# A change to a kernel

A Trainium2 kernel in raw Bass. Each change is traced through the code before it is run; then its result is given, and at the end why.

## The inputs

The reference program's inputs, by name, type and shape:

~~~text
x: float32 [8, 512, 256]
condB_tauraws: float32 [8]
cond_256: float32 [8, 64]
condB_bn2: float32 [8]
cond_1024: float32 [8, 256]
itok_B_0_2: int32 [8]
L0_cond_tau_ctx: float32 []
L0_cond_Wg: float32 [256, 512]
L0_cond_bg: float32 [256]
L0_cond_Wn1: float32 [64, 256]
L0_cond_bn1: float32 [64]
L0_cond_Wsoma: float32 [256, 256]
L0_cond_bsoma: float32 [256]
L0_cond_Wtemp: float32 [256, 256]
L0_cond_btemp: float32 [256]
L0_cond_Wout: float32 [256, 256]
L0_cond_gamma: float32 [256]
L0_cond_beta: float32 [256]
L1_cond_expert_wi: float32 [4, 256, 1024]
L1_cond_expert_wo: float32 [4, 1024, 256]
L1_cond_share_wi: float32 [3, 256, 1024]
L1_cond_share_wo: float32 [3, 1024, 256]
L1_cond_gate_vecs: float32 [3, 4]
L1_cond_gate_w1: float32 [1024, 256]
L1_cond_gate_w2: float32 [256, 4]
~~~

## The kernel

This version passes the check below. Parts that the changes do not touch are left out, as marked.

~~~python
from contextlib import ExitStack
import numpy as np
import concourse.bass as bass
from concourse import mybir
ALU = mybir.AluOpType
ACT = mybir.ActivationFunctionType
F32 = mybir.dt.float32
F32R = mybir.dt.float32r
I32 = mybir.dt.int32
AX_X = mybir.AxisListType.X
P = 128
# ... lines 12 to 18 stand in the diff
TYPES = 3
FFNS = NS + 2
UF = F // 2
UT = UF // P
UNITS = FFNS * F // UF
TPF = F // P
SLOTS = FFNS * TPF
LAG = 2
NU = 4
TT = T // P
# ... lines 29 to 35 stand in the diff
    0.5: ["mod_hidden"], 1.5: ["soma"], 2.5: ["mod", "gate_hidden"], 3.5: ["gate_logits"], 4.5: ["wgate"],
    24.5: ["tgate"], 27.5: ["out"], 31.5: ["turn"],
}
PLAN_SCALAR = {
    1: ["mod_hidden"], 2: ["soma"], 3: ["mod"], 4: ["gate_exp"], 5: ["wgate"],
    23.5: ["temp_hi"], 25: ["tgate"], 26: ["sg_hi"], 29: ["ln_sqrt"], 32: ["turn"], 33.5: ["x2_hi"],
# ... lines 42 to 56 left out
def from_slot(plan, first, head):
    return {**head, **{k: names for k, names in plan.items() if k >= first}}
FIRST_PLANS = {
    "sync": from_slot(PLAN_SYNC, 8, {5: ["mod"], 6: ["modb0", "modb1"]}),
    "tensor": from_slot(PLAN_TENSOR, 8, {2.5: ["mod_hidden"], 3.5: ["soma"], 4.5: ["mod"], 5.5: ["wgate"]}),
    "scalar": from_slot(PLAN_SCALAR, 8, {0.5: ["x_hi"], 1.5: ["ctx_hi"], 3: ["mod_hidden"], 4: ["soma"], 5: ["mod"],
                                         6: ["wgate"]}),
    "vector": from_slot(PLAN_VECTOR, 7.5, {0.5: ["ctx_scan", "x_lo"], 2: ["ctx_lo"], 3.5: ["mod_hidden_lo"],
# ... lines 65 to 72 stand in the diff
AUX_BANKS = {"mod_hidden": (0,), "mod": (1,), "gate_hidden": (0,), "gate_logits": (0,)}
GATING = {"gate_hidden", "gate_logits", "gate_exp", "gate_part", "gate_spread", "gate_max", "gate_soft",
          "mix0", "mix1", "mix2", "mix3", "store"}
def later(count):
# ... lines 77 to 90 left out
def build(nc, x, w_ctx, params, types_row, types_all, shared_wi, shared_wo, expert_wi, expert_wo,
          gate_w1, out):
    mod_scratch = nc.dram_tensor("mod_scratch", [D, T], F32, kind="Internal").ap()
    with ExitStack() as ctx:
        def sb(name, shape, dt=F32):
            return ctx.enter_context(nc.sbuf_tensor(name, shape, dt))
        def sem(name):
            return ctx.enter_context(nc.semaphore(name))
        def sems(name, n):
            return [sem(f"{name}{i}") for i in range(n)]
# ... lines 101 to 108 left out
        wc_hi = sb("wc_hi", [P, W_ALL], F32R)
        wc_lo = sb("wc_lo", [P, W_ALL], F32R)
# ... lines 111 to 116 left out
        x2 = sb("x2", [P, 2, CT, T])
        x2_hi = sb("x2_hi", [P, 2, CT, T], F32R)
        x2_lo = sb("x2_lo", [P, 2, CT, T], F32R)
        xt = sb("xt", [P, CT, T])
# ... lines 121 to 124 left out
        ctxt = sb("ctxt", [P, CT, T])
        temporal = sb("temporal", [P, CT, T])
        soma = sb("soma", [P, CT, T])
        gates = sb("gates", [P, CT, T])
        trace = sb("trace", [P, CT, T])
        modh = sb("modh", [P, T])
        modh_hi = sb("modh_hi", [P, T], F32R)
        modh_lo = sb("modh_lo", [P, T], F32R)
        mod = sb("mod", [D, T])
        modb = sb("modb", [P, 2, 2, T])
        normed = sb("normed", [P, TT, E])
        ident = sb("ident", [P, P])
        ones = sb("ones", [P, P])
# ... lines 138 to 152 left out
        g = sb("g", [P, 4])
        stats = sb("stats", [P, TT, 6])
        meanvar = sb("meanvar", [P, TT, 2])
        std = sb("std", [P, TT])
# ... lines 157 to 175 stand in the diff
        wo_hi_ready = sem("wo_hi_ready")
        wi_ready = sem("wi_ready")
        wo_ready = sem("wo_ready")
        up_done = sem("up_done")
# ... lines 180 to 184 left out
        aux_ready = sems("aux_ready", 2)
        aux_free = sems("aux_free", 2)
# ... lines 187 to 196 left out
        mod_ready = sem("mod_ready")
        mod_stored = sem("mod_stored")
        modb_loaded = sems("modb_loaded", 2)
# ... lines 200 to 216 left out
        x2_ready = sem("x2_ready")
# ... lines 218 to 228 left out
        open_hidden = sem("open_hidden")
        open_modh = sem("open_modh")
        open_mod = sem("open_mod")
        open_modded = sem("open_modded")
# ... lines 233 to 238 stand in the diff
        open_in_dve = sem("open_in_dve")
        open_trace = sem("open_trace")
        open_sum = sem("open_sum")
        open_temp_hi = sem("open_temp_hi")
        open_temp_split = sem("open_temp_split")
        open_tgate = sem("open_tgate")
        open_tsig = sem("open_tsig")
# ... lines 246 to 249 left out
        open_stats = sem("open_stats")
        open_meanvar = sem("open_meanvar")
        open_std = sem("open_std")
# ... lines 253 to 259 stand in the diff
        def y_at(i, parity):
            return 4 if i == 1 and parity else i
# ... lines 262 to 269 stand in the diff
            return par[:, c + i:c + i + 1]
        def drive(eng, mixture, beside):
            ctx_uses, gating_uses = (6, 6), (2, 0)
# ... lines 273 to 277 left out
            def run(b, parity, p, last):
# ... lines 279 to 305 left out
        def _(sp):
            expert = {}
            def load_wi(b, u):
                b, u, count, buf = unit_of(b, u)
                if later(count - 1):
                    sp.wait_ge(wi_ready, count - 1)
                sp.dma_start(raw_wi[:, buf, :], source(shared_wi, expert_wi, b, u)).then_inc(wi_loaded[buf], 16)
            def load_wo(b, u):
                b, u, count, buf = unit_of(b, u)
                if later(count - 1):
                    sp.wait_ge(wo_ready, count - 1)
                sp.dma_start(raw_wo[:, buf, :], source(shared_wo, expert_wo, b, u)).then_inc(wo_loaded[buf], 16)
            def source(shared, experts, b, u):
                ffn, half = u // 2, u % 2
                if ffn < NS:
                    return shared[ffn, half]
                if (ffn, half) == (NS, 0) and shared is shared_wi:
                    at = b if isinstance(b, int) else bass.ds(b, 1)
# ... lines 324 to 327 left out
            def load_x(m):
                if later(m * 2):
                    sp.wait_ge(x2_ready, m * 2)
                row = x[m] if isinstance(m, int) else x[bass.ds(m, 1)].rearrange("o p f -> (o p) f")
                sp.dma_start(xt[:, :, :].rearrange("p c t -> p (c t)"), row).then_inc(x_loaded, 16)
# ... lines 333 to 338 left out
            def beside(step, k, p):
# ... lines 340 to 342 left out
                elif step == "mod":
                    sp.wait_ge(mod_ready, n + 1)
                    sp.dma_start(mod_scratch, mod[:, :]).then_inc(mod_stored, 16)
                elif step.startswith("modb"):
                    q = int(step[-1])
                    if q == 0:
                        sp.wait_ge(mod_stored, n * 16 + 16)
                    if q >= 2:
                        sp.wait_ge(ema_in, (n - 1) * (2 * D) + 4 * (q - 1))
                    sp.dma_start(modb[:, q % 2, :, :], mod_scratch[2 * q:2 * q + 2, :].partition_broadcast(P))\
                        .then_inc(modb_loaded[q % 2], 16)
                elif step == "store":
                    sp.wait_ge(mixed, f * 8 + 8)
                    row = out[f] if isinstance(f, int) else out[bass.ds(f, 1)].rearrange("o p f -> (o p) f")
# ... lines 357 to 364 stand in the diff
            load_wi(0, 0)
            load_wo(0, 0)
            load_wi(0, 1)
# ... lines 368 to 376 stand in the diff
            sp.wait_ge(open_sum, D * CT)
            sp.dma_start(gw1[:, :, :].rearrange("p k e -> p (k e)"), gate_w1).then_inc(gw1_loaded, 16)
            sp.wait_ge(types_loaded, 32)
# ... lines 380 to 384 left out
            sp.wait_ge(out_stored, B * 16)
        @block.tensor
        def _(pe):
            def product(ps, w_hi, w_lo, x_hi, x_lo, start, stop):
                pe.matmul(ps, w_hi, x_hi, start=start, stop=False)
                pe.matmul(ps, w_hi, x_lo, start=False, stop=False)
                return pe.matmul(ps, w_lo, x_hi, start=False, stop=stop)
            def up(b, k, parity):
# ... lines 393 to 397 left out
                ps = ps_up[k % NU][:, :]
                for c in range(CT):
                    at = slice(c * UF + j * P, c * UF + (j + 1) * P)
# ... lines 401 to 403 left out
            def down(b, k):
# ... lines 405 to 409 left out
                for c in range(CT):
                    at = slice(j * E + c * P, j * E + (c + 1) * P)
# ... lines 412 to 415 left out
                    mm = product(ps_down[c][:, :], wo_hi[:, u % 2, at], wo_lo[:, u % 2, at], hid_hi[:, k % NU, :],
                                 hid_lo[:, k % NU, :], k % TPF == 0, k % TPF == TPF - 1)
                mm.then_inc(down_done, 1)
            def mixture(b, k, parity, last):
                if k + LAG < SLOTS:
                    up(b, k + LAG, parity)
# ... lines 422 to 428 stand in the diff
                    for i, (w, xh, xl) in enumerate(terms):
                        at = slice(w + m * P, w + (m + 1) * P)
                        mm = product(ps_aux[m][:, :], wc_hi[:, at], wc_lo[:, at], xh, xl, i == 0, i == len(terms) - 1)
                    mm.then_inc(aux_ready[m], 1)
            def beside(step, k, p):
                n, f = p.n, p.f
# ... lines 435 to 441 stand in the diff
                        pe.wait_ge(aux_free[0], p.aux[0]["mod_hidden"])
                    for c in range(CT):
                        at = slice(W_N1 + c * P, W_N1 + (c + 1) * P)
                        mm = product(ps_aux[0][:, :], wc_hi[:, at], wc_lo[:, at], xg_hi[:, c, :], xg_lo[:, c, :],
                                     c == 0, c == CT - 1)
                    mm.then_inc(aux_ready[0], 1)
                elif step == "mod":
# ... lines 449 to 463 stand in the diff
                        bank = t // 2
                        if t % 2 == 0:
                            if later(p.aux[bank]["out"]):
                                pe.wait_ge(aux_free[bank], p.aux[bank]["out"])
                        for c in range(CT):
                            tok = slice(t * P, (t + 1) * P)
                            at = slice(W_OUT + c * E, W_OUT + (c + 1) * E)
                            mm = product(ps_aux[bank][:, (t % 2) * E:(t % 2 + 1) * E], xg_hi[:, c, tok],
                                         xg_lo[:, c, tok], wc_hi[:, at], wc_lo[:, at], c == 0, c == CT - 1)
                        if t % 2 == 1:
                            mm.then_inc(aux_ready[bank], 1)
                elif step == "turn":
                    pe.wait_ge(normed_ready, n)
                    for c in range(CT):
# ... lines 478 to 481 left out
                        mm.then_inc(aux_ready[c], 1)
                elif step == "gate_hidden":
# ... lines 484 to 489 left out
                    mm.then_inc(aux_ready[0], 1)
                elif step == "gate_logits":
# ... lines 492 to 497 left out
                    mm.then_inc(aux_ready[0], 1)
            def context(ps, w, xh, xl, start, stop, m=0):
                at = slice(w + m * P, w + (m + 1) * P)
                return product(ps, wc_hi[:, at], wc_lo[:, at], xh, xl, start, stop)
            def fill(place):
                for _ in range(FILLERS[place]):
                    pe.matmul(ps_aux[1][:, 0:P], ones[:, :], ones[:, :], start=True, stop=True)
            def opening():
                pe.wait_ge(consts_ready, 1)
                fill("x")
                pe.wait_ge(wc_ready[0], 1)
                pe.wait_ge(x_ready, 1)
# ... lines 510 to 534 stand in the diff
                        pe.wait_ge(open_diag, at + 1)
                        pe.wait_ge(open_trace, at + 1)
                        pe.matmul(ps_down[c][:, :], diag[:, at * P:(at + 1) * P],
                                  open_traces[d % len(open_traces)][:, c, :], start=(d == 0), stop=(d == D - 1))\
                            .then_inc(open_sum, 1)
                for m in range(CT):
                    for c in range(CT):
                        pe.wait_ge(open_temp_split, c + 1)
# ... lines 543 to 548 stand in the diff
                        for c in range(CT):
                            tok = slice((2 * h + t) * P, (2 * h + t + 1) * P)
                            at = slice(W_OUT + c * E, W_OUT + (c + 1) * E)
                            mm = product(ps_up[h][:, t * E:(t + 1) * E], xg_hi[:, c, tok], xg_lo[:, c, tok],
                                         wc_hi[:, at], wc_lo[:, at], c == 0, c == CT - 1)
                    mm.then_inc(open_out, 1)
                pe.wait_ge(ident_loaded, 16)
                for h in range(2):
# ... lines 557 to 562 left out
                    mm.then_inc(open_turn, 1)
# ... lines 564 to 571 left out
        def _(act):
            def hi(out_ap, in_ap):
                return act.activation(out_ap, in_ap, ACT.Copy)
            def both(t):
                return t[:, :, :].rearrange("p c t -> p (c t)")
            def wi_round(b, u):
                b, u, count, buf = unit_of(b, u)
                act.wait_ge(wi_loaded[buf], b * (UNITS // 2 * 16) + 16 * (u // 2 + 1))
                if later(count * UT - UT):
                    act.wait_ge(up_done, count * UT - UT)
                hi(wi_hi[:, buf, :], raw_wi[:, buf, :]).then_inc(wi_hi_ready, 1)
            def wo_round(b, u):
# ... lines 584 to 587 left out
                hi(wo_hi[:, buf, :], raw_wo[:, buf, :]).then_inc(wo_hi_ready, 1)
            def relu(b, k):
# ... lines 590 to 592 left out
                act.activation(hid_hi[:, k % NU, :], ps_up[k % NU][:, :], ACT.Relu).then_inc(hid_hi_ready, 1)
            def read_out(b, ffn, parity):
# ... lines 595 to 599 left out
                for c in range(CT):
                    scale = wa_now[:, 0:1] if ffn == NS else 1.0
# ... lines 602 to 615 left out
            def beside(step, k, p):
                n, f = p.n, p.f
                if step in ("x_hi", "next_x_hi"):
                    m = n + (step == "next_x_hi")
                    act.wait_ge(x_loaded, m * 16 + 16)
                    hi(both(xg_hi), both(xt)).then_inc(x_hi_ready, 1)
                elif step in ("ctx_hi", "next_ctx_hi"):
                    m = n + (step == "next_ctx_hi")
                    act.wait_ge(ctx_ready, m * 2 + 2)
                    hi(both(ct_hi), both(ctxt)).then_inc(ctx_hi_ready, 1)
                elif step == "soma":
                    for c in range(CT):
                        act.wait_ge(aux_ready[c], p.aux[c]["soma"] + 1)
                        act.activation(soma[:, c, :], ps_aux[c][:, :], ACT.Gelu, bias=col(C_BSOMA, c))\
                            .then_inc(aux_free[c], 1)
                elif step == "mod_hidden":
                    act.wait_ge(aux_ready[0], p.aux[0]["mod_hidden"] + 1)
                    act.activation(modh[:, :], ps_aux[0][:, :], ACT.Gelu, bias=col(C_BN1)).then_inc(aux_free[0], 1)
                    act.wait_ge(aux_free[0], p.aux[0]["mod_hidden"] + 1)
                    hi(modh_hi[:, :], modh[:, :]).then_inc(modh_hi_ready, 1)
                elif step == "mod":
                    act.wait_ge(aux_ready[1], p.aux[1]["mod"] + 1)
                    act.activation(mod[:, :], ps_aux[1][0:D, :], ACT.Sigmoid, bias=par[0:D, C_BN2:C_BN2 + 1])\
                        .then_inc(aux_free[1], 1)
                    act.wait_ge(aux_free[1], p.aux[1]["mod"] + 1)
                    act.nop().then_inc(mod_ready, 1)
                elif step in ("wgate", "tgate"):
                    bias = {"wgate": C_BG, "tgate": C_BTEMP}[step]
                    for c in range(CT):
                        act.wait_ge(aux_ready[c], p.aux[c][step] + 1)
                        act.activation(gates[:, c, :], ps_aux[c][:, :], ACT.Sigmoid, bias=col(bias, c))\
                            .then_inc(aux_free[c], 1)
                elif step == "temp_hi":
                    act.wait_ge(ema_sum, (n - 1) * (2 * D) + 2 * D)
                    hi(both(ct_hi), both(temporal)).then_inc(temp_hi_ready, 1)
                elif step == "sg_hi":
                    act.wait_ge(sg_ready, (n - 1) * 2 + 2)
                    hi(both(xg_hi), both(gates)).then_inc(sg_hi_ready, 1)
                elif step == "ln_sqrt":
                    act.wait_ge(meanvar_ready, n)
                    act.activation(std[:, :], meanvar[:, :, 1], ACT.Sqrt, bias=eps[:, :]).then_inc(std_ready, 1)
                elif step == "turn":
                    if later((n - 1) * 16):
                        act.wait_ge(out_stored, (n - 1) * 16)
                    for c in range(CT):
                        act.wait_ge(aux_ready[c], p.aux[c]["turn"] + 1)
                        act.activation(x2[:, p.n_parity, c, :], ps_aux[c][:, :], ACT.Identity, bias=col(C_BETA, c),
                                       scale=col(C_GAMMA, c)).then_inc(aux_free[c], 1)
                elif step == "x2_hi":
                    act.wait_ge(x2_ready, n * 2 + 2)
                    hi(both(x2_hi[:, p.n_parity, :, :]), both(x2[:, p.n_parity, :, :])).then_inc(x2_hi_ready, 1)
                elif step == "gate_exp":
                    act.wait_ge(aux_ready[0], p.aux[0]["gate_logits"] + 1)
                    act.wait_ge(gate_max, f + 1)
                    act.activation(gsig[:, :], ps_aux[0][:, 0:4], ACT.Sigmoid, bias=gmax[:, :]).then_inc(aux_free[0], 1)
            def fetch_table(function):
                act.activation(warmth[:, :], eps[:, :], function).then_inc(warm, 1)
            def opening():
                act.wait_ge(par_loaded, 16)
                act.activation(alpha[:, :], par[:, C_TAU:C_TAU + D + 1], ACT.Exp).then_inc(alpha_exp, 1)
                act.wait_ge(consts_ready, 1)
                for c in range(CT):
                    act.activation(blend_w[:, c, :], par[:, C_BLEND + c * D:C_BLEND + (c + 1) * D], ACT.Exp,
                                   bias=soft[:, c:c + 1], accum_out=soft[:, 2 + c:3 + c]).then_inc(alpha_exp, 1)
                for t in range(TYPES):
                    act.activation(pairs[:, t, :], par[:, C_GV + t * NE:C_GV + (t + 1) * NE], ACT.Exp,
                                   bias=soft[:, 4 + t:5 + t], scale=10.0, accum_out=soft[:, 7 + t:8 + t])\
# ... lines 683 to 695 stand in the diff
                hi(modh_hi[:, :], modh[:, :]).then_inc(modh_hi_ready, 1)
                act.wait_ge(warm, 1)
                fetch_table(ACT.Sigmoid)
                act.wait_ge(open_mod, 1)
                act.activation(mod[:, :], ps_up[1][0:D, :], ACT.Sigmoid, bias=par[0:D, C_BN2:C_BN2 + 1])\
# ... lines 701 to 707 stand in the diff
                act.wait_ge(blend_ready, CT)
                act.wait_ge(ident_loaded, 16)
                for d in range(D):
                    for c in range(CT):
                        at = d * CT + c
                        act.activation(diag[:, at * P:(at + 1) * P], ident[:, :], ACT.Copy, scale=blend_w[:, c, d:d + 1])\
                            .then_inc(open_diag, 1)
                for c in range(CT):
                    act.wait_ge(open_soma, c + 1)
# ... lines 717 to 727 stand in the diff
                        act.activation(gates[:, c, half(h)], ps_aux[c][:, half(h)], ACT.Sigmoid, bias=col(C_BTEMP, c))\
                            .then_inc(open_tsig, 1)
                    for h in range(2):
                        act.wait_ge(open_sg, 2 * c + h + 1)
# ... lines 732 to 743 stand in the diff
                for h in range(2):
# ... lines 745 to 753 stand in the diff
            relu(0, 1)
            for _ in drive("scalar", mixture, beside):
                pass
        @block.vector
        def _(dve):
            def lo(out_ap, in_ap, hi_ap):
                return dve.tensor_tensor(out_ap, in_ap, f32(hi_ap), ALU.subtract)
            def both(t):
                return t[:, :, :].rearrange("p c t -> p (c t)")
            def relu_lo(b, k):
                dve.wait_ge(hid_hi_ready, b * SLOTS + (k + 1))
                dve.scalar_tensor_tensor(hid_lo[:, k % NU, :], ps_up[k % NU][:, :], 0.0, f32(hid_hi[:, k % NU, :]),
                                         ALU.max, ALU.subtract).then_inc(hid_ready, 1)
            def add_expert_b(b):
                dve.wait_ge(down_done, b * SLOTS + SLOTS)
                dve.wait_ge(y_ready, b * 8 + 8)
                for c in range(CT):
                    dve.scalar_tensor_tensor(y[:, 0, c, :], ps_down[c][:, :], wa_now[:, 1:2], y[:, 0, c, :],
                                             ALU.mult, ALU.add).then_inc(experts_ready, 1)
# ... lines 773 to 777 left out
            def shared_gate_part(b, parity):
                dve.wait_ge(y_ready, b * 8 + 6)
                for i, q in enumerate((2, 3, 4, 5, 6, 7)):
                    first = y[:, y_at(q // 2, parity), q % 2, 0:1]
                    if i == 0:
                        last = dve.tensor_scalar(gpart[:, :], gw1[:, q, :], first, None, ALU.mult)
                    else:
                        dve.wait_ge(gate_part, b * 8 + i)
                        last = dve.scalar_tensor_tensor(gpart[:, :], gw1[:, q, :], first, gpart[:, :], ALU.mult, ALU.add)
                    last.then_inc(gate_part, 1)
# ... lines 788 to 798 left out
            def mix(f, parity, i):
                at = MIX_ORDER.index(i)
                if at == 0:
                    dve.wait_ge(gate_soft, f * 6 + 6)
                for c in range(CT):
                    if at:
                        dve.wait_ge(mixed, f * 8 + (2 * at - 1 + c))
                    dve.scalar_tensor_tensor(x2[:, parity, c, :], y[:, y_at(i, parity), c, :], g[:, i:i + 1], x2[:, parity, c, :],
                                             ALU.mult, ALU.add).then_inc(mixed, 1)
            def beside(step, k, p):
                n, f = p.n, p.f
                if step in ("x_lo", "next_x_lo"):
                    m = n + (step == "next_x_lo")
                    dve.wait_ge(x_hi_ready, m + 1)
                    lo(both(xg_lo), both(xt), both(xg_hi)).then_inc(x_ready, 1)
                elif step in ("ctx_scan", "next_ctx_scan"):
                    m = n + (step == "next_ctx_scan")
                    dve.wait_ge(x_loaded, m * 16 + 16)
                    for c in range(CT):
                        dve.tensor_tensor_scan(ctxt[:, c, :], alpha[:, D:D + 1].broadcast_to([P, T]), xt[:, c, :], 0.0,
                                               ALU.mult, ALU.add).then_inc(ctx_ready, 1)
                elif step in ("ctx_lo", "next_ctx_lo"):
                    m = n + (step == "next_ctx_lo")
                    dve.wait_ge(ctx_hi_ready, m + 1)
                    lo(both(ct_lo), both(ctxt), both(ct_hi)).then_inc(ctx_split, 1)
                elif step == "mod_hidden_lo":
                    dve.wait_ge(modh_hi_ready, n + 1)
                    lo(modh_lo[:, :], modh[:, :], modh_hi[:, :]).then_inc(modh_split, 1)
                elif step == "gated":
                    for c in range(CT):
                        dve.wait_ge(aux_free[c], p.aux[c]["wgate"] + 1)
# ... lines 830 to 844 left out
                elif step.startswith("ema_out"):
# ... lines 846 to 849 left out
                    for c in range(CT):
                        dve.wait_ge(ema_trace, (n - 1) * (2 * D) + (2 * d + 1 + c))
                        if d == 0:
                            last = dve.tensor_scalar(temporal[:, c, :], trace[:, c, :], blend_w[:, c, 0:1], None, ALU.mult)
                        else:
                            last = dve.scalar_tensor_tensor(temporal[:, c, :], trace[:, c, :], blend_w[:, c, d:d + 1],
# ... lines 856 to 867 left out
                elif step == "ln_stats":
# ... lines 869 to 873 left out
                    for t in range(TT):
                        last = dve.bn_aggr(meanvar[:, t, :], stats[:, t, :])
                    last.then_inc(meanvar_ready, 1)
                elif step == "ln_norm":
# ... lines 878 to 880 left out
                    for t in range(TT):
                        last = dve.tensor_scalar(normed[:, t, :], ps_aux[t // 2][:, (t % 2) * E:(t % 2 + 1) * E],
# ... lines 883 to 896 left out
                elif step == "gate_part":
                    dve.wait_ge(experts_ready, f * 2 + 2)
                    for i, q in ((6, 0), (7, 1)):
                        dve.wait_ge(gate_part, f * 8 + i)
                        dve.scalar_tensor_tensor(gpart[:, :], gw1[:, q, :], y[:, 0, q, 0:1], gpart[:, :], ALU.mult,
                                                 ALU.add).then_inc(gate_part, 1)
                elif step == "gate_spread":
                    dve.wait_ge(aux_ready[0], p.aux[0]["gate_hidden"] + 1)
                    for c in range(CT):
                        last = dve.tensor_scalar(gspread[:, c, :], ones[:, :], ps_aux[0][:, c:c + 1], 0.0, ALU.mult, ALU.max)
                        last.then_inc(gate_spread, 1)
                    dve.wait_ge(gate_spread, f * 2 + 2)
                    dve.nop().then_inc(aux_free[0], 1)
                elif step == "gate_max":
                    dve.wait_ge(aux_ready[0], p.aux[0]["gate_logits"] + 1)
                    dve.tensor_reduce(gmax[:, :], ps_aux[0][:, 0:4], AX_X, ALU.max, negate=True).then_inc(gate_max, 1)
                elif step == "gate_soft":
                    dve.wait_ge(aux_free[0], p.aux[0]["gate_logits"] + 1)
                    dve.tensor_scalar(gexp[:, :], gsig[:, :], -1.0, 1.0, ALU.mult, ALU.add).then_inc(gate_soft, 1)
# ... lines 916 to 918 left out
                    dve.tensor_tensor(gexp[:, :], gexp[:, :], gsig[:, :], ALU.mult).then_inc(gate_soft, 1)
                    dve.wait_ge(gate_soft, f * 6 + 3)
                    dve.tensor_reduce(gsum[:, :], gexp[:, :], AX_X, ALU.add).then_inc(gate_soft, 1)
# ... lines 922 to 924 left out
                    dve.tensor_scalar(g[:, :], gexp[:, :], grec[:, :], None, ALU.mult).then_inc(gate_soft, 1)
# ... lines 926 to 950 left out
            def blend_weights():
                dve.wait_ge(alpha_exp, 1 + CT)
                step(dve.reciprocal(soft[:, 13:15], soft[:, 2:4]))
                sync()
                for c in range(CT):
                    dve.tensor_scalar(blend_w[:, c, :], blend_w[:, c, :], soft[:, 13 + c:14 + c], None, ALU.mult)\
                        .then_inc(blend_ready, 1)
            def expert_weights():
# ... lines 959 to 969 left out
                for t in range(TYPES):
                    for s in range(2):
                        if t == 0:
                            step(dve.tensor_scalar(wab[:, s, :], picks[:, t, :], pairs_s[:, s:s + 1], None, ALU.mult))
                        else:
                            step(dve.scalar_tensor_tensor(wab[:, s, :], picks[:, t, :], pairs_s[:, 2 * t + s:2 * t + s + 1],
                                                          wab[:, s, :], ALU.mult, ALU.add))
                    sync()
# ... lines 978 to 987 stand in the diff
                buf = open_traces[d % len(open_traces)]
                for c in range(CT):
                    if of_pool:
                        dve.wait_ge(open_in_pool, before * CT + c + 1)
                    else:
                        dve.wait_ge(open_in_dve, before * CT + c + 1)
                    dve.tensor_tensor_scan(buf[:, c, :], alpha[:, d:d + 1].broadcast_to([P, T]), buf[:, c, :], 0.0,
                                           ALU.mult, ALU.add).then_inc(open_trace, 1)
            def open_norm_in(h):
                dve.wait_ge(open_out, h + 1)
                for t in range(2):
                    dve.bn_stats(stats[:, 2 * h + t, :], ps_up[h][:, t * E:(t + 1) * E]).then_inc(open_stats, 1)
                for t in range(2):
                    dve.wait_ge(open_stats, 2 * h + t + 1)
                    last = dve.bn_aggr(meanvar[:, 2 * h + t, :], stats[:, 2 * h + t, :])
                last.then_inc(open_meanvar, 1)
            def open_norm_out(h):
# ... lines 1005 to 1008 left out
                for t in range(2):
                    at = 2 * h + t
                    last = dve.tensor_scalar(normed[:, at, :], ps_up[h][:, t * E:(t + 1) * E], meanvar[:, at, 0:1],
# ... lines 1012 to 1020 stand in the diff
            def opening():
                maxima_and_decays()
                dve.wait_ge(x_loaded, 16)
                for c in range(CT):
                    dve.tensor_tensor_scan(ctxt[:, c, :], alpha[:, D:D + 1].broadcast_to([P, T]), xt[:, c, :], 0.0,
                                           ALU.mult, ALU.add).then_inc(ctx_ready, 1)
# ... lines 1027 to 1039 stand in the diff
                    dve.tensor_tensor(gates[:, c, :], gates[:, c, :], xt[:, c, :], ALU.mult).then_inc(gated_ready, 1)
                dve.wait_ge(gated_ready, CT)
                for d in range(D):
                    for e, place in OPEN_VECTOR_INPUTS.items():
# ... lines 1044 to 1046 left out
                for c in range(CT):
                    dve.wait_ge(open_temp_hi, c + 1)
                    lo(ct_lo[:, c, :], ps_down[c][:, :], ct_hi[:, c, :]).then_inc(open_temp_split, 1)
                for c in range(CT):
                    for h in range(2):
                        dve.wait_ge(open_tsig, 2 * c + h + 1)
                        dve.tensor_tensor(gates[:, c, half(h)], gates[:, c, half(h)], soma[:, c, half(h)], ALU.mult)\
                            .then_inc(open_sg, 1)
                    for h in range(2):
                        dve.wait_ge(open_sg_hi, 2 * c + h + 1)
                        lo(xg_lo[:, c, half(h)], gates[:, c, half(h)], xg_hi[:, c, half(h)]).then_inc(open_sg_split, 1)
# ... lines 1058 to 1075 left out
        def _(pool):
            def wi_rest(b, u):
                b, u, count, buf = unit_of(b, u)
                pool.wait_ge(wi_hi_ready, count + 1)
                pool.tensor_tensor(wi_lo[:, buf, :], raw_wi[:, buf, :], f32(wi_hi[:, buf, :]), ALU.subtract)\
                    .then_inc(wi_ready, 1)
# ... lines 1082 to 1086 left out
            def mixture(b, k, parity, last):
# ... lines 1088 to 1090 left out
                if k % 4 == 2 and not (last and m + 2 >= UNITS):
                    wi_rest(b, m + 2)
            def open_input(d):
                if d >= len(open_traces):
                    pool.wait_ge(open_sum, (d - len(open_traces) + 1) * CT)
                pool.wait_ge(open_modb[d // 2], 16)
                for c in range(CT):
# ... lines 1098 to 1111 stand in the diff
            for _ in drive("gpsimd", mixture, None):
                pass
def kernel(**inputs):
    import concourse.bacc as bacc
    from concourse.bass_utils import run_bass_kernel_spmd
    a = {k: np.asarray(v) for k, v in inputs.items()}
    def rows(w):
        k, n = w.shape[0] // P, w.shape[1]
        return w.reshape(k, P, n).transpose(1, 0, 2).reshape(P, k * n)
    def cols(v):
        return v.reshape(-1, P).T
    def padded(w, r, c):
        out = np.zeros((r, c), np.float32)
        out[:w.shape[0], :w.shape[1]] = w
        return out
# ... lines 1127 to 1137 stand in the diff
    def wi_units(w):
        return w.reshape(-1, CT, P, 2, UF).transpose(0, 3, 2, 1, 4).reshape(-1, 2, P, CT * UF)
    def wo_units(w):
        return w.reshape(-1, 2, UT, P, E).transpose(0, 1, 3, 2, 4).reshape(-1, 2, P, UT * E)
    sent = {
        "x": np.concatenate([a["x"].reshape(B, T, CT, P).transpose(0, 3, 2, 1).reshape(B, P, CT * T),
                             np.zeros((1, P, CT * T), np.float32)]),
        "w_ctx": np.stack([w_ctx, padded(np.eye(P, dtype=np.float32), P, w_ctx.shape[1])]),
# ... lines 1146 to 1165 left out
~~~

## The check

Each version is built for the chip and then run in the instruction-level simulator with its race detector on. The run must end, and the outputs must be finite and agree with the reference within bounds. A version can fail by a data race, a semaphore race, a deadlock, NaN or inf, wrong values, a read of memory that it has not written, or a refusal by the build. The simulator fills memory that was never written with NaN and refuses most reads of bytes that still belong to an earlier tile. The race detector takes semaphore waits and drains, with what follows from them, as order. Queue order serves between TensorE's matmuls and transposes, except in the row-tile case below; on another engine it does not order a compute instruction's write after an earlier compute instruction's read, whatever the distance. It also counts as data races, when nothing orders them, two engines on one PSUM bank and 32-partition quadrant, reads included; two matmuls from different row tiles of one tiling mode into one bank and quadrant; and two Pool instructions in which different Q7 cores both read or both write the same 16 partitions, the cores being counted from each operand's start partition. A wait on an engine's compute instruction covers its earlier compute instructions. Most reads of SBUF or PSUM bytes last written under another tensor's name are refused, padding included.

## Change 1, to the kernel above

~~~diff
--- before.py
+++ after.py
@@ -12,7 +12,7 @@
 B, T, E = 8, 512, 256
 CT = E // P
 D = 8
-H1 = 64
+H1 = P // 2
 F = 1024
 NE = 4
 NS = 3
@@ -29,7 +29,7 @@
 LN_EPS = 1e-5
 W_N1, W_N2, W_GATE, W_SOMA, W_TEMP, W_OUT, W_ALL = np.cumsum(
     [0, CT * P, P, 2 * CT * E, CT * E, CT * E, CT * E]).tolist()
-W_PARTS = ((0, W_SOMA), (W_SOMA, W_ALL))
+W_PARTS = (slice(0, W_GATE), slice(W_GATE, W_SOMA), slice(W_SOMA, W_ALL))
 (C_BG, C_BSOMA, C_BTEMP, C_GAMMA, C_BETA, C_BN1, C_BN2, C_BLEND, C_TAU, C_GV, C_GW2, C_ALL) = np.cumsum(
     [0, CT, CT, CT, CT, CT, 1, 1, CT * D, D + 1, TYPES * NE, CT * 4]).tolist()
 PLAN_TENSOR = {
@@ -65,8 +65,9 @@
                                            7: ["gated"]}),
     "gpsimd": {},
 }
-FILLERS = {"x": 12, "traces": 14, "normed0": 6, "normed1": 8, "x2": 14}
-OPEN_VECTOR_INPUTS = {0: 0, 3: 2, 5: 4}
+FILLERS = {"x": 9, "out": 8, "normed0": 3, "normed1": 6, "x2": 12}
+OPEN_SPREAD = 2
+OPEN_VECTOR_INPUTS = {0: 0, 1: 1, 4: 3, 6: 5}
 GATE_PART_SLOT = 33
 MIX_ORDER = (1, 2, 3, 0)
 HALF = T // 2
@@ -157,19 +158,21 @@
         rstd = sb("rstd", [P, TT])
         eps = sb("eps", [P, 1])
         warmth = sb("warmth", [P, 1])
+        select = sb("select", [D, OPEN_SPREAD, P])
         ps_up = [ctx.enter_context(nc.psum_tensor(f"ps_up{i}", [P, T], F32)) for i in range(NU)]
         ps_down = [ctx.enter_context(nc.psum_tensor(f"ps_down{i}", [P, T], F32)) for i in range(CT)]
         ps_aux = [ctx.enter_context(nc.psum_tensor(f"ps_aux{i}", [P, T], F32)) for i in range(2)]
         par_loaded = sem("par_loaded")
         types_loaded = sem("types_loaded")
-        wc_loaded = sems("wc_loaded", 2)
+        wc_loaded = sems("wc_loaded", len(W_PARTS))
         ident_loaded = sem("ident_loaded")
         consts_ready = sem("consts_ready")
         consts_chain = sem("consts_chain")
         alpha_exp = sem("alpha_exp")
         blend_ready = sem("blend_ready")
         wc_hi_ready = sem("wc_hi_ready")
-        wc_ready = sems("wc_ready", 2)
+        wc_hi_last = sem("wc_hi_last")
+        wc_ready = sems("wc_ready", len(W_PARTS))
         wi_loaded = sems("wi_loaded", 2)
         wo_loaded = sems("wo_loaded", 2)
         wi_hi_ready = sem("wi_hi_ready")
@@ -233,6 +236,8 @@
         open_wgate = sem("open_wgate")
         open_wsig = sem("open_wsig")
         open_soma = sem("open_soma")
+        open_select = sem("open_select")
+        open_spread = sem("open_spread")
         open_modb = sems("open_modb", D // 2)
         open_diag = sem("open_diag")
         open_in_pool = sem("open_in_pool")
@@ -253,7 +258,7 @@
         open_rstd = sem("open_rstd")
         open_normed = sem("open_normed")
         open_turn = sem("open_turn")
-        open_turned = sem("open_turned")
+        open_base = sem("open_base")
         open_x2_hi = sem("open_x2_hi")
         def f32(ap):
             return ap.bitcast(F32)
@@ -262,8 +267,8 @@
         raw_wc = y[:, :, :, :].rearrange("p i c t -> p (i c t)")
         open_modulation = y[:, 1:5, :, :]
         diag = gw1[:, :, :].rearrange("p k e -> p (k e)")
-        open_traces = [trace[:, :, :], temporal[:, :, :], y[:, 0, :, :], x2[:, 0, :, :], x2[:, 1, :, :],
-                       ctxt[:, :, :]]
+        open_traces = [trace[:, :, :], temporal[:, :, :], x2[:, 0, :, :], x2[:, 1, :, :], ctxt[:, :, :],
+                       y[:, 0, :, :]]
         def half(h):
             return slice(h * HALF, (h + 1) * HALF)
         def col(c, i=0):
@@ -357,8 +362,8 @@
                     sp.dma_start(row, x2[:, p.f_parity, :, :].rearrange("p c t -> p (c t)")).then_inc(out_stored, 16)
             sp.dma_start(par[:, :], params).then_inc(par_loaded, 16)
             load_x(0)
-            for i, (start, end) in enumerate(W_PARTS):
-                sp.dma_start(raw_wc[:, start:end], w_ctx[0][:, start:end]).then_inc(wc_loaded[i], 16)
+            for i, part in enumerate(W_PARTS):
+                sp.dma_start(raw_wc[:, part], w_ctx[0][:, part]).then_inc(wc_loaded[i], 16)
             sp.dma_start(ident[:, :], w_ctx[1][:, 0:P]).then_inc(ident_loaded, 16)
             sp.dma_start(types_sb[:, :], types_row).then_inc(types_loaded, 16)
             sp.dma_start(types_b[:, :], types_all).then_inc(types_loaded, 16)
@@ -368,9 +373,9 @@
             sp.wait_ge(mod_ready, 1)
             sp.dma_start(mod_scratch, mod[:, :]).then_inc(mod_stored, 16)
             sp.wait_ge(mod_stored, 16)
-            for i in range(2):
+            for i in range(len(W_PARTS)):
                 sp.wait_ge(wc_ready[i], 1)
-            for q in range(D // 2):
+            for q in range(OPEN_SPREAD // 2, D // 2):
                 sp.dma_start(open_modulation[:, q, :, :], mod_scratch[2 * q:2 * q + 2, :].partition_broadcast(P))\
                     .then_inc(open_modb[q], 16)
             load_wo(0, 1)
@@ -422,7 +427,11 @@
                 elif not last:
                     up(b + 1, k + LAG - SLOTS, 1 - parity)
                 down(b, k)
-            def project(p, stage, first, terms):
+            def modulation(ps):
+                at = slice(W_N2, W_N2 + P)
+                pe.matmul(ps, wc_hi[:, at], modh_hi[:, :], start=True, stop=False)
+                return pe.matmul(ps, wc_hi[0:H1, at], modh_lo[0:H1, :], start=False, stop=True)
+            def project(p, stage, terms):
                 for m in range(CT):
                     if later(p.aux[m][stage]):
                         pe.wait_ge(aux_free[m], p.aux[m][stage])
@@ -435,7 +444,7 @@
                 x_terms = lambda w: [(w + c * E, xg_hi[:, c, :], xg_lo[:, c, :]) for c in range(CT)]
                 c_terms = lambda w: [(w + c * E, ct_hi[:, c, :], ct_lo[:, c, :]) for c in range(CT)]
                 if step == "soma":
-                    project(p, "soma", 0, x_terms(W_SOMA))
+                    project(p, "soma", x_terms(W_SOMA))
                 elif step == "mod_hidden":
                     pe.wait_ge(x_ready, n + 1)
                     if later(p.aux[0]["mod_hidden"]):
@@ -449,15 +458,13 @@
                     pe.wait_ge(modh_split, n + 1)
                     if later(p.aux[1]["mod"]):
                         pe.wait_ge(aux_free[1], p.aux[1]["mod"])
-                    at = slice(W_N2, W_N2 + P)
-                    product(ps_aux[1][:, :], wc_hi[:, at], wc_lo[:, at], modh_hi[:, :], modh_lo[:, :], True, True)\
-                        .then_inc(aux_ready[1], 1)
+                    modulation(ps_aux[1][:, :]).then_inc(aux_ready[1], 1)
                 elif step == "wgate":
                     pe.wait_ge(ctx_split, n + 1)
-                    project(p, "wgate", 0, x_terms(W_GATE) + c_terms(W_GATE + CT * E))
+                    project(p, "wgate", x_terms(W_GATE) + c_terms(W_GATE + CT * E))
                 elif step == "tgate":
                     pe.wait_ge(temp_split, n)
-                    project(p, "tgate", 0, c_terms(W_TEMP))
+                    project(p, "tgate", c_terms(W_TEMP))
                 elif step == "out":
                     pe.wait_ge(sg_split, n)
                     for t in range(TT):
@@ -510,25 +517,28 @@
                 for c in range(CT):
                     mm = context(ps_up[0][:, :], W_N1 + c * P, xg_hi[:, c, :], xg_lo[:, c, :], c == 0, c == CT - 1)
                 mm.then_inc(open_hidden, 1)
+                pe.wait_ge(wc_ready[1], 1)
                 for m in range(CT):
                     for c in range(CT):
                         context(ps_aux[m][:, :], W_GATE + c * E, xg_hi[:, c, :], xg_lo[:, c, :], c == 0, False, m)
                 pe.wait_ge(modh_split, 1)
-                context(ps_up[1][:, :], W_N2, modh_hi[:, :], modh_lo[:, :], True, True).then_inc(open_mod, 1)
+                modulation(ps_up[1][:, :]).then_inc(open_mod, 1)
                 pe.wait_ge(ctx_split, 1)
                 for m in range(CT):
                     for c in range(CT):
                         mm = context(ps_aux[m][:, :], W_GATE + (CT + c) * E, ct_hi[:, c, :], ct_lo[:, c, :], False,
                                      c == CT - 1, m)
                     mm.then_inc(open_wgate, 1)
-                pe.wait_ge(wc_ready[1], 1)
+                pe.wait_ge(open_select, OPEN_SPREAD)
+                pe.wait_ge(mod_ready, 1)
+                for d in range(OPEN_SPREAD):
+                    pe.matmul(ps_up[d][:, :], select[:, d, :], mod[:, :], start=True, stop=True).then_inc(open_spread, 1)
+                pe.wait_ge(wc_ready[2], 1)
                 for m in range(CT):
                     for c in range(CT):
                         mm = context(ps_up[2 + m][:, :], W_SOMA + c * E, xg_hi[:, c, :], xg_lo[:, c, :], c == 0,
                                      c == CT - 1, m)
                     mm.then_inc(open_soma, 1)
-                pe.wait_ge(open_wsig, CT)
-                fill("traces")
                 for d in range(D):
                     for c in range(CT):
                         at = d * CT + c
@@ -543,6 +553,8 @@
                         mm = context(ps_aux[m][:, :], W_TEMP + c * E, ct_hi[:, c, :], ct_lo[:, c, :], c == 0,
                                      c == CT - 1, m)
                     mm.then_inc(open_tgate, 1)
+                pe.wait_ge(open_tsig, 2 * CT)
+                fill("out")
                 for h in range(2):
                     pe.wait_ge(open_sg_split, 3 + h)
                     for t in range(2):
@@ -683,13 +695,12 @@
                         .then_inc(alpha_exp, 1)
                 act.wait_ge(x_loaded, 16)
                 hi(both(xg_hi), both(xt)).then_inc(x_hi_ready, 1)
-                act.wait_ge(wc_loaded[0], 16)
-                hi(wc_hi[:, slice(*W_PARTS[0])], raw_wc[:, slice(*W_PARTS[0])]).then_inc(wc_hi_ready, 1)
+                for i in range(2):
+                    act.wait_ge(wc_loaded[i], 16)
+                    hi(wc_hi[:, W_PARTS[i]], raw_wc[:, W_PARTS[i]]).then_inc(wc_hi_ready, 1)
+                fetch_table(ACT.Gelu)
                 act.wait_ge(ctx_ready, CT)
                 hi(both(ct_hi), both(ctxt)).then_inc(ctx_hi_ready, 1)
-                act.wait_ge(wc_loaded[1], 16)
-                hi(wc_hi[:, slice(*W_PARTS[1])], raw_wc[:, slice(*W_PARTS[1])]).then_inc(wc_hi_ready, 1)
-                fetch_table(ACT.Gelu)
                 act.wait_ge(open_hidden, 1)
                 act.activation(modh[:, :], ps_up[0][:, :], ACT.Gelu, bias=col(C_BN1)).then_inc(open_modh, 1)
                 act.wait_ge(open_modh, 1)
@@ -701,7 +712,6 @@
                     .then_inc(open_modded, 1)
                 act.wait_ge(open_modded, 1)
                 act.activation(mod[:, :], mod[:, :], ACT.Copy, bias=0.5).then_inc(mod_ready, 1)
-                wi_round(0, 0)
                 for c in range(CT):
                     act.wait_ge(open_wgate, c + 1)
                     act.activation(gates[:, c, :], ps_aux[c][:, :], ACT.Sigmoid, bias=col(C_BG, c)).then_inc(open_wsig, 1)
@@ -717,11 +727,14 @@
                     act.activation(soma[:, c, :], ps_up[2 + c][:, :], ACT.Gelu, bias=col(C_BSOMA, c))
                 act.wait_ge(warm, 2)
                 fetch_table(ACT.Sigmoid)
+                wi_round(0, 0)
                 wo_round(0, 0)
                 wi_round(0, 1)
                 for c in range(CT):
                     act.wait_ge(open_sum, (D - 1) * CT + c + 1)
                     hi(ct_hi[:, c, :], ps_down[c][:, :]).then_inc(open_temp_hi, 1)
+                for c in range(CT):
+                    act.activation(x2[:, 0, c, :], xt[:, c, :], ACT.Identity, bias=col(C_BETA, c)).then_inc(open_base, 1)
                 for c in range(CT):
                     act.wait_ge(open_tgate, c + 1)
                     for h in range(2):
@@ -732,12 +745,6 @@
                         hi(xg_hi[:, c, half(h)], gates[:, c, half(h)]).then_inc(open_sg_hi, 1)
                 act.wait_ge(warm, 3)
                 fetch_table(ACT.Sqrt)
-                def scale_shift(h):
-                    act.wait_ge(open_turn, h + 1)
-                    for c in range(CT):
-                        last = act.activation(x2[:, 0, c, half(h)], ps_up[2 + h][:, c * HALF:(c + 1) * HALF],
-                                              ACT.Identity, bias=col(C_BETA, c), scale=col(C_GAMMA, c))
-                    last.then_inc(open_turned, 1)
                 def x2_round(h):
                     act.wait_ge(x2_ready, h + 1)
                     hi(x2_hi[:, 0, :, half(h)], x2[:, 0, :, half(h)]).then_inc(open_x2_hi, 1)
@@ -745,9 +752,7 @@
                     act.wait_ge(open_meanvar, h + 1)
                     act.activation(std[:, 2 * h:2 * h + 2], meanvar[:, 2 * h:2 * h + 2, 1], ACT.Sqrt, bias=eps[:, :])\
                         .then_inc(open_std, 1)
-                scale_shift(0)
                 x2_round(0)
-                scale_shift(1)
                 x2_round(1)
             opening()
             relu(0, 0)
@@ -978,10 +983,15 @@
             def open_input(d):
                 if d >= len(open_traces):
                     dve.wait_ge(open_sum, (d - len(open_traces) + 1) * CT)
-                dve.wait_ge(open_modb[d // 2], 16)
-                for c in range(CT):
-                    dve.tensor_tensor(open_traces[d % len(open_traces)][:, c, :], open_modulation[:, d // 2, d % 2, :],
-                                      gates[:, c, :], ALU.mult).then_inc(open_in_dve, 1)
+                if d < OPEN_SPREAD:
+                    dve.wait_ge(open_spread, d + 1)
+                    modulation = ps_up[d][:, :]
+                else:
+                    dve.wait_ge(open_modb[d // 2], 16)
+                    modulation = open_modulation[:, d // 2, d % 2, :]
+                for c in range(CT):
+                    dve.tensor_tensor(open_traces[d % len(open_traces)][:, c, :], modulation, gates[:, c, :], ALU.mult)\
+                        .then_inc(open_in_dve, 1)
             def open_scan(d):
                 of_pool = d not in OPEN_VECTOR_INPUTS
                 before = sum((e in OPEN_VECTOR_INPUTS) != of_pool for e in range(d))
@@ -1012,9 +1022,12 @@
                                              rstd[:, at:at + 1], ALU.subtract, ALU.mult)
                 last.then_inc(open_normed, 1)
             def open_residual(h):
-                dve.wait_ge(open_turned, h + 1)
-                dve.tensor_tensor(x2[:, 0, :, half(h)], x2[:, 0, :, half(h)], xt[:, :, half(h)], ALU.add)\
-                    .then_inc(x2_ready, 1)
+                dve.wait_ge(open_base, CT)
+                dve.wait_ge(open_turn, h + 1)
+                for c in range(CT):
+                    last = dve.scalar_tensor_tensor(x2[:, 0, c, half(h)], ps_up[2 + h][:, c * HALF:(c + 1) * HALF],
+                                                    col(C_GAMMA, c), x2[:, 0, c, half(h)], ALU.mult, ALU.add)
+                last.then_inc(x2_ready, 1)
             def open_x2_lo(h):
                 dve.wait_ge(open_x2_hi, h + 1)
                 return lo(x2_lo[:, 0, :, half(h)], x2[:, 0, :, half(h)], x2_hi[:, 0, :, half(h)])
@@ -1027,13 +1040,22 @@
                 dve.wait_ge(x_hi_ready, 1)
                 lo(both(xg_lo), both(xt), both(xg_hi)).then_inc(x_ready, 1)
                 dve.wait_ge(wc_hi_ready, 1)
-                lo(wc_lo[:, slice(*W_PARTS[0])], raw_wc[:, slice(*W_PARTS[0])], wc_hi[:, slice(*W_PARTS[0])])\
-                    .then_inc(wc_ready[0], 1)
+                lo(wc_lo[:, W_PARTS[0]], raw_wc[:, W_PARTS[0]], wc_hi[:, W_PARTS[0]])
+                at = slice(W_N2, W_N2 + P)
+                lo(wc_hi[H1:P, at], raw_wc[H1:P, at], wc_hi[H1:P, at]).then_inc(wc_ready[0], 1)
+                dve.wait_ge(wc_hi_ready, 2)
+                lo(wc_lo[:, W_PARTS[1]], raw_wc[:, W_PARTS[1]], wc_hi[:, W_PARTS[1]]).then_inc(wc_ready[1], 1)
+                dve.wait_ge(wc_loaded[2], 16)
+                dve.tensor_copy(wc_hi[:, W_PARTS[2]], raw_wc[:, W_PARTS[2]]).then_inc(wc_hi_last, 1)
                 dve.wait_ge(ctx_hi_ready, 1)
                 lo(both(ct_lo), both(ctxt), both(ct_hi)).then_inc(ctx_split, 1)
-                blend_weights()
+                dve.wait_ge(ident_loaded, 16)
+                for d in range(OPEN_SPREAD):
+                    dve.tensor_scalar(select[:, d, :], ones[0:D, :], ident[0:D, d:d + 1], None, ALU.mult)\
+                        .then_inc(open_select, 1)
                 dve.wait_ge(modh_hi_ready, 1)
                 lo(modh_lo[:, :], modh[:, :], modh_hi[:, :]).then_inc(modh_split, 1)
+                blend_weights()
                 expert_weights()
                 for c in range(CT):
                     dve.wait_ge(open_wsig, c + 1)
@@ -1098,14 +1120,14 @@
                     pool.tensor_tensor(open_traces[d % len(open_traces)][:, c, :], open_modulation[:, d // 2, d % 2, :],
                                        gates[:, c, :], ALU.mult).then_inc(open_in_pool, 1)
             def opening():
-                pool.wait_ge(wc_hi_ready, 2)
-                pool.tensor_tensor(wc_lo[:, slice(*W_PARTS[1])], raw_wc[:, slice(*W_PARTS[1])],
-                                   f32(wc_hi[:, slice(*W_PARTS[1])]), ALU.subtract).then_inc(wc_ready[1], 1)
-                wi_rest(0, 0)
+                pool.wait_ge(wc_hi_last, 1)
+                pool.tensor_tensor(wc_lo[:, W_PARTS[2]], raw_wc[:, W_PARTS[2]], f32(wc_hi[:, W_PARTS[2]]), ALU.subtract)\
+                    .then_inc(wc_ready[2], 1)
                 pool.wait_ge(gated_ready, CT)
                 for d in range(D):
                     if d not in OPEN_VECTOR_INPUTS:
                         open_input(d)
+                wi_rest(0, 0)
                 wo_rest(0, 0)
                 wi_rest(0, 1)
             opening()
@@ -1127,11 +1149,11 @@
     def every(v):
         return np.tile(v.reshape(1, -1), (P, 1))
     w_ctx = np.concatenate([
-        rows(padded(a["L0_cond_Wn1"].T, E, P)), padded(a["cond_256"].T, P, P), rows(a["L0_cond_Wg"].T),
+        rows(np.tile(a["L0_cond_Wn1"].T, (1, 2))), padded(np.tile(a["cond_256"].T, (2, 1)), P, P), rows(a["L0_cond_Wg"].T),
         rows(a["L0_cond_Wsoma"].T), rows(a["L0_cond_Wtemp"].T), rows(a["L0_cond_Wout"].T)], axis=1)
     params = np.concatenate([
         cols(a["L0_cond_bg"]), cols(a["L0_cond_bsoma"]), cols(a["L0_cond_btemp"]), cols(a["L0_cond_gamma"]),
-        cols(a["L0_cond_beta"]), padded(a["L0_cond_bn1"][:, None], P, 1), padded(a["condB_bn2"][:, None], P, 1),
+        cols(a["L0_cond_beta"]), np.tile(a["L0_cond_bn1"][:, None], (2, 1)), padded(a["condB_bn2"][:, None], P, 1),
         a["cond_1024"].reshape(D, CT, P).transpose(2, 1, 0).reshape(P, CT * D),
         every(np.concatenate([a["condB_tauraws"], a["L0_cond_tau_ctx"].reshape(1)])),
         every(a["L1_cond_gate_vecs"]), rows(a["L1_cond_gate_w2"])], axis=1)
~~~

### Trace

1. Hunks, in order.
   - H1 becomes P // 2 = 64, the same value.
   - W_PARTS becomes three slices.
   - FILLERS gets new counts and places; OPEN_SPREAD = 2; OPEN_VECTOR_INPUTS is {0:0, 1:1, 4:3, 6:5}.
   - New tile `select` [8, 2, 128]; wc_loaded and wc_ready grow to three; wc_hi_last, open_select, open_spread and open_base appear; open_turned goes.
   - open_traces is reordered: y[:, 0] moves from index 2 to 5.
   - SP: three weight loads, waits on three wc_ready, modulation loads only for q = 1..3.
   - PE: `modulation` with two matmuls, the spread matmuls into ps_up[0] and ps_up[1], fill("out") in place of fill("traces").
   - ACT: two rounds of wc_hi, wi_round(0, 0) later, x2 base by Identity, scale_shift removed.
   - DVE: open_input from PSUM for d < 2, open_residual fused, weight remainders and an in-place write of wc_hi[64:128, W_N2], select.
   - Pool: part 2 remainder, wi_rest(0, 0) later.
   - Host: tiled Wn1, cond_256 and bn1.

2. Arithmetic of `modulation`. Wn1 is tiled to 128 hidden columns and bn1 to 128 rows, so modh rows 64..127 repeat rows 0..63. cond_256 is tiled to 128 rows. After DVE's in-place write, wc_hi rows 64..127 at W_N2 hold raw minus hi. The first matmul gives hi·h_hi + lo·h_hi; the second, over rows 0..63, adds hi·h_lo. That is the old three-term product. The values agree, provided rows 64..127 are written in the right order.

3. Where those rows are written. CT·P = 256, so W_N1 = 0, W_N2 = 256, W_GATE = 384, W_SOMA = 1408, W_ALL = 2944. W_PARTS[0] is columns 0..383 and includes the W_N2 columns 256..383. The lines:
   `dve.wait_ge(wc_hi_ready, 1)`
   `lo(wc_lo[:, W_PARTS[0]], raw_wc[:, W_PARTS[0]], wc_hi[:, W_PARTS[0]])`
   `at = slice(W_N2, W_N2 + P)`
   `lo(wc_hi[H1:P, at], raw_wc[H1:P, at], wc_hi[H1:P, at]).then_inc(wc_ready[0], 1)`
   The wait covers ACT's write of wc_hi part 0, so neither DVE read is early. The first `lo` reads wc_hi partitions 0..127, columns 0..383. The second writes wc_hi partitions 64..127, columns 256..383. Does anything order that write after the first instruction's read?

4. `lo` is a bare `dve.tensor_tensor` with no wait inside. The first call has no then_inc, and between the two calls stands only a Python slice. So no semaphore or drain lies between a read and a later overlapping write on the VectorE queue. The check states that queue order on an engine other than TensorE does not order a compute instruction's write after an earlier compute instruction's read. The Trainium skill's VectorE page also says that the DRAIN there is a start-to-start gap and not a data-visibility fence, and it offers no rule for overlapping write-after-read. Nothing in the printed lines supplies an order, and the pair is met on every run. The in-place read of the second call belongs to the same instruction and is no problem. The overlap stands as an unordered pair.

5. Other users of those rows: PE reads them in `modulation` after modh_split, and modh_split follows wc_ready[0] on the DVE queue; PE itself waited on wc_ready[0]. Ordered.

6. raw_wc aliases y, columns 0..2943. SP loads for q = 1..3 cover y[:, 2..4] from column 2048, behind all three wc_ready: part 2's readers are DVE's copy and Pool's subtract, both before wc_ready[2]. d = 5 on Pool writes y[:, 0], columns 0..1023, after gated_ready ≥ 2. That increment is from DVE after its lo of parts 0 and 1, and DVE had waited for ACT's two rounds. Closed.

7. open_traces: d = 4 on DVE writes ctxt. DVE's own earlier read, `lo(both(ct_lo), ...)`, is followed by `dve.wait_ge(gated_ready, CT)`, a wait on a later DVE instruction, which covers it; ACT's read is behind ctx_hi_ready. d = 6 reuses trace behind open_sum ≥ 2, and d = 7 on Pool reuses temporal behind open_sum ≥ 4. Closed.

8. Spread: select is written by DVE from ones and ident after ident_loaded; PE waits open_select ≥ 2. mod is complete at mod_ready. The matmul has K = 8 and M = 128 and writes ps_up[0] and ps_up[1]. ACT's read of ps_up[0] (modh) and of ps_up[1] (mod) precede mod_ready on ACT, and the waited increment covers both. DVE waits open_spread ≥ d + 1 before reading. Could the K = 64 matmul clash with the K = 128 one in its bank? They have different tiling modes, and TensorE queue order serves. Closed.

9. x2 base: ACT waited open_sum ≥ 16 before writing x2[:, 0], so PE's sum over trace 2 has finished and the scans before it. DVE waits open_base ≥ 2 and open_turn ≥ h + 1, then adds ps_up[2 + h] · gamma; the operands are one PSUM input and one SBUF input, which VectorE may take. x2_ready still counts two. Semaphore open_turned has no printed user left.

10. fill("out") writes ps_aux[1] after open_tsig ≥ 4, so ACT's sigmoid reads there are done. DVE's copy of wc_hi part 2 and Pool's subtract are joined by wc_hi_last. fetch_table counts for warm stay at 1, 2, 3. No cycle shows: PE's spread needs mod, which needs ps_up[1] from PE's earlier matmul; ACT's moved wi_round waits only on its load. Lines between, some left out, are not needed.

11. Weighing: steps 5 to 10 leave only ordered accesses. Step 4 is the one fault, independent of schedule and early in the opening. Values would probably be right if the instructions ran in order, so the race report is what should come first. Forecast: an unordered read and write of wc_hi[64:128, 256:384] on VectorE.

Verdict before the run: it fails with a data race (chance of passing: 7 in 100).

### Result

The version failed with a data race.

~~~text
RaceCondition: Single-core race (core 0)
WRITE(wc_hi) without proper synchronization with prior op READ(wc_hi) which is DVE instruction #11, but this WRITE is only synchronized with DVE instructions through #7.
Prior Instruction I-5046 : DVE TensorTensor wait:S[wc_hi_ready]>=1 out=[dt.float32r@wc_lo_set:[[2944, 128], [1, 384]]] in=[dt.float32@y_set:[[5120, 128], [1, 384]], dt.float32@wc_hi_set:[[2944, 128], [1, 384]]] op=AluOpType.subtract 
Current Instruction I-5047 : DVE TensorTensor out=[dt.float32r@wc_hi_set+188672:[[2944, 64], [1, 128]]] in=[dt.float32@y_set+327936:[[5120, 64], [1, 128]], dt.float32@wc_hi_set+188672:[[2944, 64], [1, 128]]] op=AluOpType.subtract  update:S[wc_ready0]++1
~~~

## Trying a fix

Step 4 found this fault. I-5046 (DVE #11) is the first `lo`, reading `wc_hi`; I-5047 is the in-place write, ordered only through #7. The repair tried here orders that write after #11; a dedicated semaphore does so without changing the counts of `wc_ready[0]`.

~~~diff
--- before.py
+++ after.py
@@ -173,4 +173,5 @@
         wc_hi_ready = sem("wc_hi_ready")
         wc_hi_last = sem("wc_hi_last")
+        wc_lo_first = sem("wc_lo_first")
         wc_ready = sems("wc_ready", len(W_PARTS))
         wi_loaded = sems("wi_loaded", 2)
@@ -1041,5 +1042,6 @@
                 lo(both(xg_lo), both(xt), both(xg_hi)).then_inc(x_ready, 1)
                 dve.wait_ge(wc_hi_ready, 1)
-                lo(wc_lo[:, W_PARTS[0]], raw_wc[:, W_PARTS[0]], wc_hi[:, W_PARTS[0]])
+                lo(wc_lo[:, W_PARTS[0]], raw_wc[:, W_PARTS[0]], wc_hi[:, W_PARTS[0]]).then_inc(wc_lo_first, 1)
+                dve.wait_ge(wc_lo_first, 1)
                 at = slice(W_N2, W_N2 + P)
                 lo(wc_hi[H1:P, at], raw_wc[H1:P, at], wc_hi[H1:P, at]).then_inc(wc_ready[0], 1)
~~~

The first `lo` now raises `wc_lo_first` on completion and VectorE waits for it before writing the upper rows, so the read is over. The semaphore has one increment and one waiter, and the increment depends on nothing later, so no cycle arises. One semaphore more must fit the 256 on the core, of which some are reserved. A second fault may still show, likeliest where `select` reads `ones`, whose writer stands in a left-out line. Chance of passing: 84 in 100.

The patched version passed the check.

The run confirms that waiting on `wc_lo_first` before the in-place write cures the race; the patched version was not run on a chip. The order is no wider than the overlap calls for, and the change's aims stay. Another place would be the first `lo`, narrowed to columns `0:W_N2`, as no printed line reads `wc_lo` at `W_N2`. The forecast's worry over `ones` guessed at a left-out line, and no such fault was reported.

## Why change 1 failed

The rule is the check's: on an engine other than TensorE, queue order does not order a compute instruction's write after an earlier compute instruction's read, so a wait or a drain must stand between them.

Before the change the same first `lo` was safe because no later printed line wrote the `wc_hi` columns that it read; ACT's second round wrote only columns from `W_SOMA` on.

As far as the printed code shows, a chip would not be harmed: a late read could spoil only `wc_lo[64:128, 256:384]`, which no printed line reads. The Trainium skill's VectorE page also models a hold: an instruction whose input starts in another quadrant than the last SBUF read starts only when every earlier Vector instruction has finished. The first `lo` starts at partition 0 and the second at partition 64, so by that model the second is held. The check does not count this as order; the patch supplies the order that it does count.

The trace in hindsight. The forecast was right. Step 4 decided it, with the columns from step 3: its finding that no wait or drain stands between the two instructions holds. Its side remark that the page offers no rule for such a pair is wrong, since the model of held instructions described above bears on it. Step 10's "waits only on its load" rests on left-out lines, since `unit_of` and `later` decide whether `wi_round` also waits on `up_done`. Step 11's "Values would probably be right" was not tested on the failing version. The patched version adds only one semaphore and its wait, so its pass bears out steps 5 to 10 in finding no further fault under this check; it settles nothing about a chip.

To carry over. When a change adds a write to part of a buffer on an engine other than TensorE, in place or not, check whether an earlier instruction of that engine reads the same partitions and columns with no wait or drain between, and whether that read is still needed.
